# Two-layer gated graph convolution in raw Bass: one adjacency pass shared by both layers, then a paired second pass over the remaining upper tiles

A Trainium2 kernel in raw Bass, reviewed for correctness before it was run.

## The reference

~~~python
import numpy as np
import jax
import jax.numpy as jnp
def _softmax(x, axis=-1):
    return jax.nn.softmax(x, axis=axis)
def _gelu(x):
    return jax.nn.gelu(x, approximate=True)
def _silu(x):
    return jax.nn.silu(x)
def _sigmoid(x):
    return jax.nn.sigmoid(x)
def _layernorm(x, axis=-1, eps=1e-05):
    m = jnp.mean(x, axis=axis, keepdims=True)
    v = jnp.var(x, axis=axis, keepdims=True)
    return (x - m) / jnp.sqrt(v + eps)
def _scatter_add(tgt, idx, src, axis=0):
    return tgt.at[idx].add(src)
def _segment_sum(src, seg, n):
    return jax.ops.segment_sum(src, seg, n)
kernel_name = 'mk_adj_preln_d1_adj_r2_b6136f'
def setup_inputs(seed: int=0):
    np.random.seed(seed)
    _w = jnp.asarray
    def _rec_inputs():
        import jax
        import jax.numpy as jnp
        _gk = jax.random.key(seed)
        x = 0.0002141 + 1 * jax.random.normal(jax.random.fold_in(_gk, 1), (8192, 64), jnp.float32)
        _w = (1.0 + jnp.arange(8192, dtype=jnp.float32)) ** (-0.5)
        _w = _w / _w.mean()
        _pij = jnp.clip(0.000976562 * _w[:, None] * _w[None, :], 0.0, 1.0)
        _a = jax.random.uniform(jax.random.fold_in(_gk, 2), (8192, 8192)) < _pij
        _a = jnp.logical_or(_a, jnp.eye(8192, dtype=bool))
        _af = _a.astype(jnp.float32)
        _af = _af * jax.random.uniform(jax.random.fold_in(_gk, 3), (8192, 8192), jnp.float32, 0.05, 1)
        adj = _af
        return (x, adj)
    x, adj = _rec_inputs()
    def _L0_gnn_setup():
        import jax, jax.numpy as jnp
        import numpy as np
        N, D = (6144, 64)
        def _ggc(x, adj, W, wih, whh, bih, bhh):
            m = adj @ (x @ W)
            gi = m @ wih.T + bih
            gh = x @ whh.T + bhh
            i_r, i_z, i_n = jnp.split(gi, 3, axis=-1)
            h_r, h_z, h_n = jnp.split(gh, 3, axis=-1)
            r = jax.nn.sigmoid(i_r + h_r)
            z = jax.nn.sigmoid(i_z + h_z)
            n = jnp.tanh(i_n + r * h_n)
            return (1.0 - z) * n + z * x
        key = jax.random.key(seed)
        ks = jax.random.split(key, 8)
        s = 1.0 / np.sqrt(D)
        return {'x': jax.random.normal(ks[0], (N, D), jnp.float32), 'adj': jax.random.uniform(ks[1], (N, N), jnp.float32), 'W1': jax.random.normal(ks[2], (D, D), jnp.float32) * s, 'wih1': jax.random.normal(ks[3], (3 * D, D), jnp.float32) * s, 'whh1': jax.random.normal(ks[4], (3 * D, D), jnp.float32) * s, 'bih1': jnp.zeros((3 * D,), jnp.float32), 'bhh1': jnp.zeros((3 * D,), jnp.float32), 'W2': jax.random.normal(ks[5], (D, D), jnp.float32) * s, 'wih2': jax.random.normal(ks[6], (3 * D, D), jnp.float32) * s, 'whh2': jax.random.normal(ks[7], (3 * D, D), jnp.float32) * s, 'bih2': jnp.zeros((3 * D,), jnp.float32), 'bhh2': jnp.zeros((3 * D,), jnp.float32)}
    _L0_gnn_all = _L0_gnn_setup()
    _L0_gnn_in = {k: v for k, v in _L0_gnn_all.items() if k in ('W1', 'wih1', 'whh1', 'bih1', 'bhh1', 'W2', 'wih2', 'whh2', 'bih2', 'bhh2')}
    del _L0_gnn_all
    return {'x': x, 'adj': adj, 'L0_gnn_W1': _L0_gnn_in['W1'], 'L0_gnn_wih1': _L0_gnn_in['wih1'], 'L0_gnn_whh1': _L0_gnn_in['whh1'], 'L0_gnn_bih1': _L0_gnn_in['bih1'], 'L0_gnn_bhh1': _L0_gnn_in['bhh1'], 'L0_gnn_W2': _L0_gnn_in['W2'], 'L0_gnn_wih2': _L0_gnn_in['wih2'], 'L0_gnn_whh2': _L0_gnn_in['whh2'], 'L0_gnn_bih2': _L0_gnn_in['bih2'], 'L0_gnn_bhh2': _L0_gnn_in['bhh2']}
def reference(x, adj, L0_gnn_W1, L0_gnn_wih1, L0_gnn_whh1, L0_gnn_bih1, L0_gnn_bhh1, L0_gnn_W2, L0_gnn_wih2, L0_gnn_whh2, L0_gnn_bih2, L0_gnn_bhh2):
    import jax
    import jax.numpy as jnp
    def _L0_gnn_ref(x, adj, W1, wih1, whh1, bih1, bhh1, W2, wih2, whh2, bih2, bhh2):
        import jax, jax.numpy as jnp
        import numpy as np
        N, D = (6144, 64)
        def _ggc(x, adj, W, wih, whh, bih, bhh):
            m = adj @ (x @ W)
            gi = m @ wih.T + bih
            gh = x @ whh.T + bhh
            i_r, i_z, i_n = jnp.split(gi, 3, axis=-1)
            h_r, h_z, h_n = jnp.split(gh, 3, axis=-1)
            r = jax.nn.sigmoid(i_r + h_r)
            z = jax.nn.sigmoid(i_z + h_z)
            n = jnp.tanh(i_n + r * h_n)
            return (1.0 - z) * n + z * x
        h = jax.nn.relu(_ggc(x, adj, W1, wih1, whh1, bih1, bhh1))
        return jax.nn.relu(_ggc(h, adj, W2, wih2, whh2, bih2, bhh2))
    h = jnp.maximum(_layernorm(x, axis=-1), 0.0)
    x = x + _L0_gnn_ref(h, adj, L0_gnn_W1, L0_gnn_wih1, L0_gnn_whh1, L0_gnn_bih1, L0_gnn_bhh1, L0_gnn_W2, L0_gnn_wih2, L0_gnn_whh2, L0_gnn_bih2, L0_gnn_bhh2)
    return x
_drawn_inputs = setup_inputs
def setup_inputs(seed=0):
    import zlib
    import numpy as np
    out = dict(_drawn_inputs(seed))
    spreads = {'L0_gnn_bih1': (0.0, 0.328),
     'L0_gnn_bhh1': (0.0, 0.573),
     'L0_gnn_bih2': (0.0, 0.33),
     'L0_gnn_bhh2': (0.0, 0.543)}
    factors = {}
    for name, (base, spread) in spreads.items():
        noise = np.random.default_rng([zlib.crc32(name.encode()), seed]).standard_normal(out[name].shape)
        drawn = base * np.exp(spread * noise) if base else spread * noise
        out[name] = jnp.asarray(drawn.astype(out[name].dtype))
    for name, factor in factors.items():
        out[name] = (out[name] * factor).astype(out[name].dtype)
    return out
~~~

## The kernel

A first version; none has passed the check yet.

The kernel computes layer norm, two GRU-style graph convolutions over an 8192×8192 adjacency, and the residual, with five hand-synchronised engines. While layer 1 sweeps row block t, tiles left of the diagonal also feed layer 2 through a 128-wide stationary holding Y2 and Y1, and the diagonal and next-column tiles are held until the new Y2 exists. The second pass reads only the remaining upper tiles, pairing row j with row 14−j so that every trip has 14 tiles. Gate work for finished rows is spread between the tile products of the following trip.

~~~python
import concourse.bass as bass
from concourse import mybir
from contextlib import ExitStack
def adjacency_gru_two_layers(nc: bass.Bass, adj: bass.AP, x: bass.AP, consts: bass.AP, out: bass.AP):
    fp32, bf16 = mybir.dt.float32, mybir.dt.bfloat16
    ALU, ACT, AX = mybir.AluOpType, mybir.ActivationFunctionType, mybir.AxisListType
    N, D = 8192, 64
    P = 128
    BLK = 512
    NB = N // BLK
    C = BLK // P
    FAR = NB - 2
    RING = FAR // 2
    STAGES = 2
    TILES = NB * NB
    PAIRS = FAR // 2
    Q = 4
    BQ = NB // Q
    EPS = 1e-5
    Y2, Y1 = slice(0, D), slice(D, 2 * D)
    LO, HI = slice(0, D), slice(D, 2 * D)
    WG = [slice(0, 256), slice(256, 512)]
    BIAS = [slice(512, 768), slice(768, 1024)]
    BHH = [slice(1024, 1152), slice(1152, 1280)]
    W = [slice(1280, 1344), slice(1344, 1408)]
    IDENT = slice(1408, 1536)
    ctx = ExitStack()
    with ctx:
        def sb(name, shape, dt=fp32):
            return ctx.enter_context(nc.sbuf_tensor(name, shape, dt))
        def pb(name, shape):
            return ctx.enter_context(nc.psum_tensor(name, shape, fp32))
        def sem(name):
            return ctx.enter_context(nc.semaphore(name))
        cst = sb("cst", [P, 1536])
        eps = sb("eps", [P, 1])
        zeros = sb("zeros", [P, BLK], bf16)
        y = sb("y", [P, NB, C, 2 * D])
        feat = sb("feat", [P, NB, BLK])
        h_tok = sb("h_tok", [P, NB * C, D])
        ring = sb("ring", [P, RING, C, BLK])
        near = sb("near", [P, 2, C, BLK])
        diag = sb("diag", [P, C, BLK])
        stage = sb("stage", [P, STAGES, C, 2 * D])
        cat = sb("cat", [P, BLK])
        m_sum = sb("m_sum", [P, BLK])
        m_up = sb("m_up", [P, BLK])
        m_diag_up = sb("m_diag_up", [P, BLK])
        gates = sb("gates", [P, C, 256])
        rz = sb("rz", [P, C, 2 * D])
        n_pre = sb("n_pre", [P, C, D])
        n_gate = sb("n_gate", [P, C, D])
        h_mix = sb("h_mix", [P, C, D])
        h_new = sb("h_new", [P, C, D])
        hT_new = sb("hT_new", [D, BLK])
        y2_new = sb("y2_new", [P, C, D])
        x_blk = sb("x_blk", [P, C, D])
        ln_stat = sb("ln_stat", [P, Q, 3, BQ * C])
        ln_sq = diag[:, :, :].rearrange("p c (k d) -> p (c k) d", d=D)
        acc_low = pb("acc_low", [P, BLK])
        acc_up = pb("acc_up", [P, BLK])
        acc_a = pb("acc_a", [P, BLK])
        acc_b = pb("acc_b", [P, BLK])
        g_ps = pb("g_ps", [P, C, 256])
        t_ps = pb("t_ps", [P, BLK])
        y_ps = pb("y_ps", [P, C, D])
        consts_in = sem("consts_in")
        x_in = [sem(f"x_in{k}") for k in range(Q)]
        zeros_set = sem("zeros_set")
        eps_set = sem("eps_set")
        x_squared = sem("x_squared")
        x_centred = sem("x_centred")
        squares_summed = sem("squares_summed")
        std_ready = sem("std_ready")
        h0_ready = sem("h0_ready")
        h0_transposed = sem("h0_transposed")
        h0T_copied = sem("h0T_copied")
        y1_multiplied = sem("y1_multiplied")
        y1_copied = sem("y1_copied")
        ring_in = [sem(f"ring_in{k}") for k in range(RING)]
        near_in = sem("near_in")
        diag_in = sem("diag_in")
        stage_ready = sem("stage_ready")
        tile_done = sem("tile_done")
        up_read = sem("up_read")
        low_read = sem("low_read")
        up_moved = sem("up_moved")
        low_moved = sem("low_moved")
        diag_moved = sem("diag_moved")
        cat_h = sem("cat_h")
        cat_m = sem("cat_m")
        gates_done = sem("gates_done")
        gates_ready = sem("gates_ready")
        rz_ready = sem("rz_ready")
        n_pre_ready = sem("n_pre_ready")
        n_ready = sem("n_ready")
        h_new_ready = sem("h_new_ready")
        hT_done = sem("hT_done")
        hT_ready = sem("hT_ready")
        h_kept = sem("h_kept")
        y2_done = sem("y2_done")
        y2_new_ready = sem("y2_new_ready")
        y2_ready = sem("y2_ready")
        diag_m2_done = sem("diag_m2_done")
        near_m2_done = sem("near_m2_done")
        diag_m2_moved = sem("diag_m2_moved")
        near_m2_moved = sem("near_m2_moved")
        held_read = sem("held_read")
        x_blk_in = sem("x_blk_in")
        x_blk_used = sem("x_blk_used")
        out_ready = sem("out_ready")
        out_written = sem("out_written")
        dve_step = sem("dve_step")
        sp_passed = sem("sp_passed")
        pool_passed = sem("pool_passed")
        dve_passed = sem("dve_passed")
        block = ctx.enter_context(nc.Block())
        def within(v, low, high):
            if isinstance(v, int):
                return v
            return nc.s_assert_within(v, low, high, skip_runtime_bounds_check_because="the branch taken bounds it")
        @block.sync
        def _(sp):
            sp.dma_start(h_tok[:, 0:BQ * C, :], x[:, 0:BQ * C, :]).then_inc(x_in[0], 16)
            sp.dma_start(cst[:, :], consts).then_inc(consts_in, 16)
            for k in range(1, Q):
                part = slice(k * BQ * C, (k + 1) * BQ * C)
                sp.dma_start(h_tok[:, part, :], x[:, part, :]).then_inc(x_in[k], 16)
            for q in range(RING):
                sp.dma_start(ring[:, q], adj[0, q]).then_inc(ring_in[q], 16)
            with sp.Fori(0, NB) as t:
                for q in range(FAR):
                    if q == RING:
                        slot = sp.snap(t & 1)
                        sp.wait_ge(held_read, t)
                        sp.sem_inc(sp_passed, 1)
                        sp.dma_start(near[:, slot], adj[t, NB - 1]).then_inc(near_in, 16)
                        sp.dma_start(diag[:, :, :], adj[t, NB - 2]).then_inc(diag_in, 16)
                    done = sp.snap(NB * t + q + 1)
                    if q < RING:
                        sp.wait_ge(tile_done, done)
                        sp.sem_inc(sp_passed, 1)
                        sp.dma_start(ring[:, q], adj[t, q + RING]).then_inc(ring_in[q], 16)
                    else:
                        with sp.If(t < NB - 1):
                            row = sp.snap(within(t + 1, 1, NB - 1))
                            sp.wait_ge(tile_done, done)
                            sp.sem_inc(sp_passed, 1)
                            sp.dma_start(ring[:, q - RING], adj[row, q - RING]).then_inc(ring_in[q - RING], 16)
                        with sp.Else():
                            sp.wait_ge(tile_done, done)
                            sp.sem_inc(sp_passed, 1)
                            sp.dma_start(ring[:, q - RING], adj[0, q - RING]).then_inc(ring_in[q - RING], 16)
            def load_again(j, q, done, least=0):
                s = q % RING
                row_a = sp.snap(within(FAR - j, 0, NB - 1))
                if least > q:
                    sp.wait_ge(tile_done, done)
                    sp.sem_inc(sp_passed, 1)
                    sp.dma_start(ring[:, s], adj[row_a, q]).then_inc(ring_in[s], 16)
                    return
                def row_b():
                    row = sp.snap(within(j, 0, q))
                    col = sp.snap(within(q - j, 0, q))
                    sp.wait_ge(tile_done, done)
                    sp.sem_inc(sp_passed, 1)
                    sp.dma_start(ring[:, s], adj[row, col]).then_inc(ring_in[s], 16)
                if q >= PAIRS - 1:
                    row_b()
                    return
                with sp.If(j > q):
                    sp.wait_ge(tile_done, done)
                    sp.sem_inc(sp_passed, 1)
                    sp.dma_start(ring[:, s], adj[row_a, q]).then_inc(ring_in[s], 16)
                with sp.Else():
                    row_b()
            with sp.Fori(0, PAIRS) as j:
                for q in range(FAR):
                    done = sp.snap(TILES + FAR * j + q + 1)
                    if q < RING:
                        load_again(j, q + RING, done)
                    else:
                        with sp.If(j < PAIRS - 1):
                            load_again(within(j + 1, 1, PAIRS - 1), q - RING, done, 1)
                        with sp.Else():
                            sp.wait_ge(tile_done, done)
                            sp.sem_inc(sp_passed, 1)
                            sp.dma_start(ring[:, q - RING], adj[PAIRS, q - RING]).then_inc(ring_in[q - RING], 16)
        @block.gpsimd
        def _(pool):
            def stage_first(s, t, need):
                b = s % STAGES
                if s == NB - 2:
                    g, split = t + 1, NB - 1
                elif s == NB - 1:
                    g, split = t, None
                else:
                    g, split = t + 2 + s, NB - 2 - s
                if split is None or isinstance(t, int):
                    g = g if isinstance(g, int) else pool.snap(g)
                    need()
                    pool.tensor_copy(stage[:, b, :, Y1], y[:, g, :, Y1]).then_inc(stage_ready, 1)
                    return
                with pool.If(t < split):
                    gu = pool.snap(within(g, 0, NB - 1))
                    need()
                    pool.tensor_copy(stage[:, b, :, Y1], y[:, gu, :, Y1]).then_inc(stage_ready, 1)
                with pool.Else():
                    gl = pool.snap(within(g - NB, 0, NB - 1))
                    need()
                    pool.tensor_copy(stage[:, b, :, :], y[:, gl, :, :]).then_inc(stage_ready, 1)
            def stage_again(s, j, need, least=0):
                b = s % STAGES
                if least > s:
                    ga = pool.snap(within(NB - j + s, 0, NB - 1))
                    need()
                    pool.tensor_copy(stage[:, b, :, Y2], y[:, ga, :, Y2]).then_inc(stage_ready, 1)
                    return
                if s >= PAIRS - 1:
                    need()
                    pool.tensor_copy(stage[:, b, :, Y2], y[:, s + 2, :, Y2]).then_inc(stage_ready, 1)
                    return
                with pool.If(j > s):
                    ga = pool.snap(within(NB - j + s, 0, NB - 1))
                    need()
                    pool.tensor_copy(stage[:, b, :, Y2], y[:, ga, :, Y2]).then_inc(stage_ready, 1)
                with pool.Else():
                    need()
                    pool.tensor_copy(stage[:, b, :, Y2], y[:, s + 2, :, Y2]).then_inc(stage_ready, 1)
            def keep_h(row, count):
                at = pool.snap(row * C) if not isinstance(row, int) else row * C
                pool.wait_ge(hT_ready, count)
                pool.sem_inc(pool_passed, 1)
                pool.tensor_copy(feat[LO, row], hT_new[:, :])
                pool.tensor_copy(h_tok[:, bass.ds(at, C), :], h_new[:, :, :]).then_inc(h_kept, 1)
            def cat_hidden(row, count):
                pool.wait_ge(gates_done, count)
                pool.sem_inc(pool_passed, 1)
                pool.tensor_copy(cat[LO, :], feat[LO, row]).then_inc(cat_h, 1)
            pool.memset(eps[:, :], EPS).then_inc(eps_set, 1)
            pool.memset(zeros[:, :], 0.0).then_inc(zeros_set, 1)
            pool.wait_ge(y1_copied, NB)
            for s in range(STAGES):
                stage_first(s, 0, lambda: None)
            with pool.Fori(0, NB) as t:
                for s in range(NB):
                    n = s + STAGES
                    done = pool.snap(NB * t + s + 1)
                    def need():
                        pool.wait_ge(tile_done, done)
                        pool.sem_inc(pool_passed, 1)
                    if n == FAR - 1:
                        pool.wait_ge(y2_ready, t)
                        pool.sem_inc(pool_passed, 1)
                    if n < NB:
                        stage_first(n, t, need)
                    else:
                        with pool.If(t < NB - 1):
                            stage_first(n - NB, within(t + 1, 1, NB - 1), need)
                    if s == FAR - 4:
                        with pool.If(t >= 1):
                            keep_h(pool.snap(within(t - 1, 0, NB - 2)), t)
                    if s == FAR - 2:
                        cat_hidden(t, t)
            keep_h(NB - 1, NB)
            pool.wait_ge(h_kept, NB)
            cat_hidden(NB - 1, NB)
            pool.wait_ge(tile_done, TILES)
            for s in range(STAGES):
                pool.tensor_copy(stage[:, s, :, Y2], y[:, s + 2, :, Y2]).then_inc(stage_ready, 1)
            with pool.Fori(0, PAIRS) as j:
                for s in range(FAR):
                    n = s + STAGES
                    done = pool.snap(TILES + FAR * j + s + 1)
                    def need():
                        pool.wait_ge(tile_done, done)
                        pool.sem_inc(pool_passed, 1)
                    if n < FAR:
                        if n == FAR - 1:
                            pool.wait_ge(y2_ready, NB)
                        stage_again(n, j, need)
                    else:
                        with pool.If(j < PAIRS - 1):
                            stage_again(n - FAR, within(j + 1, 1, PAIRS - 1), need, 1)
                        with pool.Else():
                            need()
                            pool.tensor_copy(stage[:, n - FAR, :, Y2], y[:, PAIRS + 2 + n - FAR, :, Y2])\
                                .then_inc(stage_ready, 1)
                    if s == 0:
                        cat_hidden(pool.snap(within(FAR - j, PAIRS, FAR)), NB + 1 + 2 * j)
                    if s == 6:
                        cat_hidden(j, NB + 2 + 2 * j)
            first = TILES + FAR * PAIRS
            for s in range(STAGES, PAIRS):
                pool.wait_ge(tile_done, first + s - STAGES + 1)
                pool.tensor_copy(stage[:, s % STAGES, :, Y2], y[:, PAIRS + 2 + s, :, Y2]).then_inc(stage_ready, 1)
            cat_hidden(PAIRS, NB + 1 + 2 * PAIRS)
        @block.tensor
        def _(pe):
            def halves(acc, st, cols, tile, first=False):
                for c in range(C):
                    half = (LO, HI)[c % 2]
                    last = pe.matmul(acc[half, :], st[:, c, cols], tile[:, c, :], start=first and c < 2, stop=True,
                                     skip_group_check=True)
                return last
            def full(acc, st, tile):
                for c in range(C):
                    last = pe.matmul(acc[:, :], st[:, c, :], tile[:, c, :], start=False, stop=True,
                                     skip_group_check=True)
                return last
            def clear(acc):
                pe.matmul(acc[:, :], zeros[:, 0:P], zeros[:, :], start=True, stop=True)
            def gate_products(layer, count):
                pe.wait_ge(cat_h, count)
                pe.wait_ge(cat_m, count)
                for c in range(C):
                    last = pe.matmul(g_ps[:, c, :], cat[:, c * P:(c + 1) * P], cst[:, WG[layer]], start=True,
                                     stop=True)
                last.then_inc(gates_done, 1)
            def transpose_h(count):
                pe.wait_ge(h_new_ready, count)
                for c in range(C):
                    last = pe.matmul(t_ps[LO, c * P:(c + 1) * P], h_new[:, c, :], cst[:, IDENT], start=True, stop=True)
                last.then_inc(hT_done, 1)
            def new_y2(count):
                pe.wait_ge(hT_ready, count)
                for c in range(C):
                    last = pe.matmul(y_ps[:, c, :], hT_new[:, c * P:(c + 1) * P], cst[LO, W[1]], start=True,
                                     stop=True)
                last.then_inc(y2_done, 1)
            def held_diag(count):
                pe.wait_ge(y2_new_ready, count)
                halves(acc_b, y2_new, slice(0, D), diag, first=True).then_inc(diag_m2_done, 1)
            def held_near(parity):
                halves(acc_a, y2_new, slice(0, D), near[:, parity], first=True).then_inc(near_m2_done, 1)
            pe.wait_ge(consts_in, 16)
            t_banks, y_banks = (t_ps, acc_low), (y_ps, acc_up[:, 0:C * D].rearrange("p (c d) -> p c d", d=D))
            def transpose_h0(b):
                pe.wait_ge(h0_ready, b // BQ + 1)
                for c in range(C):
                    last = pe.matmul(t_banks[b % 2][LO, c * P:(c + 1) * P], h_tok[:, b * C + c, :], cst[:, IDENT], start=True, stop=True)
                last.then_inc(h0_transposed, 1)
            transpose_h0(0)
            for b in range(NB):
                if b + 1 < NB:
                    if b >= 1:
                        pe.wait_ge(h0T_copied, b)
                    transpose_h0(b + 1)
                pe.wait_ge(h0T_copied, b + 1)
                if b >= 2:
                    pe.wait_ge(y1_copied, b - 1)
                for c in range(C):
                    last = pe.matmul(y_banks[b % 2][:, c, :], feat[LO, b, c * P:(c + 1) * P], cst[LO, W[0]],
                                     start=True, stop=True)
                last.then_inc(y1_multiplied, 1)
            pe.wait_ge(zeros_set, 1)
            pe.wait_ge(y1_copied, NB)
            def held_work(q, t, parity, layer_count):
                if q == 0:
                    gate_products(0, layer_count)
                elif q == 4:
                    transpose_h(layer_count)
                elif q == 5:
                    new_y2(layer_count)
                elif q == 6:
                    held_diag(layer_count)
            with pe.Fori(0, NB // 2) as u:
                for parity in range(2):
                    t = pe.snap(2 * u + parity)
                    pe.wait_ge(up_read, t)
                    clear(acc_up)
                    pe.wait_ge(low_read, t)
                    clear(acc_low)
                    for q in range(FAR):
                        s, slot = q % STAGES, ring[:, q % RING]
                        pe.wait_ge(stage_ready, NB * t + q + 1)
                        pe.wait_ge(ring_in[q % RING], 32 * t + 16 * (q // RING + 1))
                        with pe.If(t < NB - 2 - q):
                            halves(acc_up, stage[:, s], Y1, slot).then_inc(tile_done, 1)
                        with pe.Else():
                            full(acc_low, stage[:, s], slot).then_inc(tile_done, 1)
                        if q in (0, 4, 5, 6):
                            if parity:
                                held_work(q, t, parity, t)
                            else:
                                with pe.If(u >= 1):
                                    held_work(q, t, parity, t)
                        if q == 6:
                            with pe.If(u >= 1):
                                held_near(parity)
                    pe.wait_ge(stage_ready, NB * t + NB - 1)
                    pe.wait_ge(near_in, 16 * t + 16)
                    with pe.If(t < NB - 1):
                        halves(acc_up, stage[:, 0], Y1, near[:, parity]).then_inc(tile_done, 1)
                    with pe.Else():
                        full(acc_low, stage[:, 0], near[:, parity]).then_inc(tile_done, 1)
                    pe.wait_ge(stage_ready, NB * t + NB)
                    pe.wait_ge(diag_in, 16 * t + 16)
                    pe.wait_ge(held_read, t)
                    halves(acc_a, stage[:, 1], Y1, diag, first=True).then_inc(tile_done, 1)
            for q in (0, 4, 5, 6):
                held_work(q, NB, 0, NB)
            held_near(0)
            def row_products(q, n_items, uses):
                pe.wait_ge(stage_ready, n_items)
                pe.wait_ge(ring_in[q % RING], uses)
            gate_products(1, NB + 1)
            with pe.Fori(0, PAIRS) as j:
                for acc, free in ((acc_up, up_read), (acc_low, low_read)):
                    pe.wait_ge(free, NB + j)
                    clear(acc)
                for q in range(FAR):
                    row_products(q, TILES + FAR * j + q + 1, 32 * NB + 32 * j + 16 * (q // RING + 1))
                    if q >= PAIRS - 1:
                        halves(acc_up, stage[:, q % STAGES], Y2, ring[:, q % RING]).then_inc(tile_done, 1)
                    else:
                        with pe.If(j > q):
                            halves(acc_low, stage[:, q % STAGES], Y2, ring[:, q % RING]).then_inc(tile_done, 1)
                        with pe.Else():
                            halves(acc_up, stage[:, q % STAGES], Y2, ring[:, q % RING]).then_inc(tile_done, 1)
                    if q == 0:
                        with pe.If(j >= 1):
                            gate_products(1, NB + 2 * j)
                    if q == 6:
                        with pe.If(j >= 1):
                            gate_products(1, NB + 1 + 2 * j)
            pe.wait_ge(up_read, NB + PAIRS)
            clear(acc_up)
            for q in range(PAIRS):
                row_products(q, TILES + FAR * PAIRS + q + 1, 32 * NB + 32 * PAIRS + 16)
                halves(acc_up, stage[:, q % STAGES], Y2, ring[:, q % RING]).then_inc(tile_done, 1)
                if q == 0:
                    gate_products(1, NB + 2 * PAIRS)
                if q == 4:
                    gate_products(1, NB + 1 + 2 * PAIRS)
            gate_products(1, NB + 2 + 2 * PAIRS)
        @block.scalar
        def _(act):
            def copy_h0T(b):
                act.wait_ge(h0_transposed, b + 1)
                act.activation(feat[LO, b], (t_ps, acc_low)[b % 2][LO, :], ACT.Copy).then_inc(h0T_copied, 1)
            def copy_y1(b):
                act.wait_ge(y1_multiplied, b + 1)
                src = y_ps if b % 2 == 0 else acc_up[:, 0:C * D].rearrange("p (c d) -> p c d", d=D)
                act.activation(y[:, b, :, Y1], src[:, :, :], ACT.Copy).then_inc(y1_copied, 1)
            act.wait_ge(eps_set, 1)
            for k in range(Q):
                part = slice(k * BQ * C, (k + 1) * BQ * C)
                act.wait_ge(x_centred, k + 1)
                act.activation(ln_sq[:, (k % 2) * BQ * C:(k % 2 + 1) * BQ * C, :], h_tok[:, part, :],
                               ACT.Square).then_inc(x_squared, 1)
                act.wait_ge(squares_summed, k + 1)
                act.activation(ln_stat[:, k, 2, :], ln_stat[:, k, 2, :], ACT.Sqrt, bias=eps[:, :], scale=1.0 / D)\
                    .then_inc(std_ready, 1)
                if k >= 1:
                    for b in range((k - 1) * BQ, k * BQ):
                        copy_h0T(b)
                        copy_y1(b)
            for b in range((Q - 1) * BQ, NB):
                copy_h0T(b)
                copy_y1(b)
            def gate_functions(count):
                act.wait_ge(gates_ready, count)
                act.activation(rz[:, :, :], gates[:, :, 0:2 * D], ACT.Sigmoid).then_inc(rz_ready, 1)
                act.wait_ge(n_pre_ready, count)
                act.activation(n_gate[:, :, :], n_pre[:, :, :], ACT.Tanh).then_inc(n_ready, 1)
            with act.Fori(0, NB) as t:
                act.wait_ge(tile_done, NB * t + NB - 1)
                act.activation(m_up[HI, :], acc_up[LO, :], ACT.Copy).then_inc(up_moved, 1)
                act.activation(feat[HI, t], acc_low[LO, :], ACT.Copy).then_inc(low_moved, 1)
                act.wait_ge(tile_done, NB * t + NB)
                act.activation(m_diag_up[HI, :], acc_a[LO, :], ACT.Copy).then_inc(diag_moved, 1)
                gate_functions(t + 1)
                act.wait_ge(h_kept, t)
                act.wait_ge(hT_done, t + 1)
                act.activation(hT_new[:, :], t_ps[LO, :], ACT.Copy).then_inc(hT_ready, 1)
                act.wait_ge(diag_m2_done, t + 1)
                act.activation(m_up[HI, :], acc_b[LO, :], ACT.Copy).then_inc(diag_m2_moved, 1)
                with act.If(t >= 1):
                    act.wait_ge(near_m2_done, t)
                    act.activation(m_diag_up[HI, :], acc_a[LO, :], ACT.Copy).then_inc(near_m2_moved, 1)
            def finish_row(row, count, order):
                at = row * C if isinstance(row, int) else act.snap(row * C)
                act.wait_ge(x_blk_used, order)
                act.dma_start(x_blk[:, :, :], x[:, bass.ds(at, C), :]).then_inc(x_blk_in, 16)
                gate_functions(count)
                act.wait_ge(out_ready, order + 1)
                act.dma_start(out[:, bass.ds(at, C), :], h_new[:, :, :]).then_inc(out_written, 16)
            finish_row(NB - 1, NB + 1, 0)
            with act.Fori(0, PAIRS) as j:
                act.wait_ge(tile_done, TILES + FAR * j + FAR)
                act.activation(m_up[HI, :], acc_low[LO, :], ACT.Copy).then_inc(low_moved, 1)
                act.activation(m_diag_up[HI, :], acc_up[LO, :], ACT.Copy).then_inc(up_moved, 1)
                finish_row(act.snap(within(FAR - j, PAIRS, FAR)), NB + 2 + 2 * j, 2 * j + 1)
                finish_row(j, NB + 3 + 2 * j, 2 * j + 2)
            act.wait_ge(tile_done, TILES + FAR * PAIRS + PAIRS)
            act.activation(m_diag_up[HI, :], acc_up[LO, :], ACT.Copy).then_inc(up_moved, 1)
            finish_row(PAIRS, NB + 2 + 2 * PAIRS, 2 * PAIRS + 1)
            act.wait_ge(out_written, 16 * NB)
        @block.vector
        def _(dve):
            class Chain:
                n = 0
            def step(ins):
                Chain.n += 1
                ins.then_inc(dve_step, 1)
                dve.wait_ge(dve_step, Chain.n)
            def new_chain():
                Chain.n = 0
                dve.sem_clear(dve_step)
            for k in range(Q):
                part = h_tok[:, k * BQ * C:(k + 1) * BQ * C, :]
                mean, rstd, var = (ln_stat[:, k, r, :] for r in range(3))
                dve.wait_ge(x_in[k], 16)
                step(dve.tensor_reduce(mean, part, AX.X, ALU.add))
                step(dve.tensor_scalar(mean, mean, 1.0 / D, None, ALU.mult))
                dve.tensor_tensor(part, part, mean.unsqueeze(2).to_broadcast([P, BQ * C, D]), ALU.subtract)\
                    .then_inc(x_centred, 1)
                dve.wait_ge(x_squared, k + 1)
                dve.tensor_reduce(var, ln_sq[:, (k % 2) * BQ * C:(k % 2 + 1) * BQ * C, :], AX.X, ALU.add)\
                    .then_inc(squares_summed, 1)
                dve.wait_ge(std_ready, k + 1)
                step(dve.reciprocal(rstd, var))
                dve.scalar_tensor_tensor(out=part, in0=part, scalar=0.0,
                                         in1=rstd.unsqueeze(2).to_broadcast([P, BQ * C, D]),
                                         op0=ALU.max, op1=ALU.mult).then_inc(h0_ready, 1)
            dve.wait_ge(consts_in, 16)
            for layer in range(2):
                rz_bias = cst[:, BIAS[layer].start:BIAS[layer].start + 2 * D]
                step(dve.tensor_tensor(rz_bias, rz_bias, cst[:, BHH[layer]], ALU.add))
            def new_state(layer, row, count):
                at = row * C if isinstance(row, int) else dve.snap(row * C)
                h = h_tok[:, bass.ds(at, C), :]
                dve.wait_ge(gates_done, count)
                dve.tensor_tensor(gates[:, :, :], g_ps[:, :, :],
                                  cst[:, BIAS[layer]].unsqueeze(1).to_broadcast([P, C, 256]), ALU.add)\
                    .then_inc(gates_ready, 1)
                dve.wait_ge(rz_ready, count)
                step(dve.tensor_tensor(n_pre[:, :, :], rz[:, :, 0:D], gates[:, :, 3 * D:4 * D], ALU.mult))
                dve.tensor_tensor(n_pre[:, :, :], n_pre[:, :, :], gates[:, :, 2 * D:3 * D], ALU.add)\
                    .then_inc(n_pre_ready, 1)
                dve.wait_ge(n_ready, count)
                step(dve.tensor_tensor(h_mix[:, :, :], h, n_gate[:, :, :], ALU.subtract))
                step(dve.tensor_tensor(h_mix[:, :, :], h_mix[:, :, :], rz[:, :, D:2 * D], ALU.mult))
                step(dve.tensor_tensor(h_mix[:, :, :], h_mix[:, :, :], n_gate[:, :, :], ALU.add))
            def add_held(acc, up, moved, count, row):
                dve.wait_ge(moved, count)
                step(dve.tensor_tensor(m_sum[HI, :], acc[HI, :], up[HI, :], ALU.add))
                return dve.tensor_tensor(feat[HI, row], m_sum[HI, :], feat[HI, row], ALU.add)
            with dve.Fori(0, NB) as t:
                new_chain()
                dve.wait_ge(up_moved, t + 1)
                ins = dve.tensor_tensor(m_sum[HI, :], acc_up[HI, :], m_up[HI, :], ALU.add)
                ins.then_inc(up_read, 1)
                dve.wait_ge(up_read, t + 1)
                dve.wait_ge(low_moved, t + 1)
                ins = dve.tensor_tensor(m_sum[HI, :], acc_low[HI, :], m_sum[HI, :], ALU.add)
                ins.then_inc(low_read, 1)
                dve.wait_ge(low_read, t + 1)
                dve.wait_ge(diag_moved, t + 1)
                step(dve.tensor_tensor(m_sum[HI, :], acc_a[HI, :], m_sum[HI, :], ALU.add))
                dve.wait_ge(gates_done, t)
                dve.tensor_tensor(cat[HI, :], m_sum[HI, :], m_diag_up[HI, :], ALU.add).then_inc(cat_m, 1)
                new_state(0, t, t + 1)
                dve.wait_ge(h_kept, t)
                dve.tensor_scalar(h_new[:, :, :], h_mix[:, :, :], 0.0, None, ALU.max).then_inc(h_new_ready, 1)
                dve.wait_ge(y2_done, t + 1)
                dve.tensor_copy(y2_new[:, :, :], y_ps[:, :, :]).then_inc(y2_new_ready, 1)
                dve.tensor_copy(y[:, t, :, Y2], y_ps[:, :, :]).then_inc(y2_ready, 1)
                step(add_held(acc_b, m_up, diag_m2_moved, t + 1, t))
                with dve.If(t >= 1):
                    add_held(acc_a, m_diag_up, near_m2_moved, t, dve.snap(within(t - 1, 0, NB - 2)))\
                        .then_inc(held_read, 1)
                with dve.Else():
                    dve.sem_inc(held_read, 1)
                dve.wait_ge(held_read, t + 1)
            def finish_row(row, count, order):
                dve.wait_ge(cat_m, count)
                new_state(1, row, count)
                if not (isinstance(order, int) and order == 0):
                    dve.wait_ge(out_written, 16 * order)
                dve.wait_ge(x_blk_in, 16 * order + 16)
                ins = dve.scalar_tensor_tensor(out=h_new[:, :, :], in0=h_mix[:, :, :], scalar=0.0,
                                               in1=x_blk[:, :, :], op0=ALU.max, op1=ALU.add)
                ins.then_inc(out_ready, 1)
                dve.wait_ge(out_ready, order + 1)
                dve.sem_inc(x_blk_used, 1)
            new_chain()
            dve.tensor_copy(cat[HI, :], feat[HI, NB - 1]).then_inc(cat_m, 1)
            finish_row(NB - 1, NB + 1, 0)
            with dve.Fori(0, PAIRS) as j:
                new_chain()
                row_a = dve.snap(within(FAR - j, PAIRS, FAR))
                dve.wait_ge(low_moved, NB + 1 + j)
                dve.tensor_tensor(m_sum[HI, :], acc_low[HI, :], m_up[HI, :], ALU.add).then_inc(low_read, 1)
                dve.wait_ge(low_read, NB + 1 + j)
                dve.tensor_tensor(cat[HI, :], m_sum[HI, :], feat[HI, row_a], ALU.add).then_inc(cat_m, 1)
                dve.wait_ge(cat_m, NB + 2 + 2 * j)
                dve.wait_ge(up_moved, NB + 1 + j)
                dve.tensor_tensor(m_sum[HI, :], acc_up[HI, :], m_diag_up[HI, :], ALU.add).then_inc(up_read, 1)
                dve.wait_ge(up_read, NB + 1 + j)
                finish_row(row_a, NB + 2 + 2 * j, 2 * j + 1)
                dve.tensor_tensor(cat[HI, :], m_sum[HI, :], feat[HI, j], ALU.add).then_inc(cat_m, 1)
                finish_row(j, NB + 3 + 2 * j, 2 * j + 2)
            new_chain()
            dve.wait_ge(up_moved, NB + 1 + PAIRS)
            step(dve.tensor_tensor(m_sum[HI, :], acc_up[HI, :], m_diag_up[HI, :], ALU.add))
            dve.tensor_tensor(cat[HI, :], m_sum[HI, :], feat[HI, PAIRS], ALU.add).then_inc(cat_m, 1)
            finish_row(PAIRS, NB + 2 + 2 * PAIRS, 2 * PAIRS + 1)
def kernel(**inputs):
    import numpy as np
    import concourse.bacc as bacc
    from concourse.bass_utils import run_bass_kernel_spmd
    N, D, P, BLK = 8192, 64, 128, 512
    NB, C = N // BLK, BLK // P
    a = {k: np.asarray(v) for k, v in inputs.items()}
    adj = a["adj"].reshape(NB, BLK, NB, C, P)
    adj_tiles = np.empty((NB, NB, P, C, BLK), adj.dtype)
    for i in range(NB):
        order = [(i + 2 + s) % NB for s in range(NB)]
        adj_tiles[i] = adj[i][:, order].transpose(1, 3, 2, 0)
    x_tok = np.ascontiguousarray(a["x"].reshape(NB * C, P, D).transpose(1, 0, 2))
    consts = np.zeros((P, 1536), np.float32)
    for layer in range(2):
        name = "L0_gnn_%s" + str(layer + 1)
        whh, wih = a[name % "whh"].T, a[name % "wih"].T
        at = 256 * layer
        consts[0:D, at:at + 2 * D] = whh[:, 0:2 * D]
        consts[D:P, at:at + 2 * D] = wih[:, 0:2 * D]
        consts[D:P, at + 2 * D:at + 3 * D] = wih[:, 2 * D:]
        consts[0:D, at + 3 * D:at + 4 * D] = whh[:, 2 * D:]
        at = 512 + 256 * layer
        consts[:, at:at + 3 * D] = a[name % "bih"]
        consts[:, at + 3 * D:at + 4 * D] = a[name % "bhh"][2 * D:]
        consts[:, 1024 + 128 * layer:1024 + 128 * (layer + 1)] = a[name % "bhh"][0:2 * D]
        consts[0:D, 1280 + D * layer:1280 + D * (layer + 1)] = a[name % "W"]
    consts[:, 1408:1536] = np.eye(P, dtype=np.float32)
    nc = bacc.Bacc("TRN2", target_bir_lowering=False, num_devices=1)
    arrays = {"adj_tiles": adj_tiles, "x_tok": x_tok, "consts": consts}
    args = [nc.dram_tensor(k, v.shape, mybir.dt.from_np(v.dtype), kind="ExternalInput").ap() for k, v in arrays.items()]
    args.append(nc.dram_tensor("out_tok", (P, NB * C, D), mybir.dt.float32, kind="ExternalOutput").ap())
    adjacency_gru_two_layers(nc, *args)
    got = run_bass_kernel_spmd(nc, [arrays], core_ids=[0]).results[0]["out_tok"]
    return np.ascontiguousarray(got.transpose(1, 0, 2)).reshape(N, D)
~~~

## The check

The check is the build for the chip, then a run in the instruction-level simulator with its race detector on. The run must end, and the outputs must be finite and agree with the reference within bounds. The ways it can end:

A. it passes
B. a data race: two accesses to the same memory (SBUF, PSUM or DRAM) that nothing orders, a PSUM bank conflict among them
C. a semaphore race: a wait that different increments can meet, or an increment or clear that is not ordered with a wait and can change what the wait sees
D. deadlock or hang: instructions wait on each other for ever, whether the build finds the cycle, the simulator stops, or the run times out
E. NaN or inf turns up in an output or on the way
F. wrong values: finite, but they differ from the reference by more than the check allows
G. a read of memory that was never written or still holds another tile's data, or an access out of bounds
H. the build refuses the kernel: no space, an operand or instruction that the hardware rules do not allow, or a check of the builder such as low-precision accumulation
I. the chip stops the program with an error

## The review, before the run

**Space and layout.** The SBUF tensors add up to about 198,400 bytes per partition, under the roughly 208 KiB usable. PSUM takes eight banks, two of them for `g_ps`. `adj_tiles[i, s]` holds column block (i+2+s)%16, which agrees with `stage_first`, `near` (s=15) and `diag` (s=14). The gate columns, biases and W slices in `consts` match the reference.

**Setup.** `ln_sq` aliases `diag`. The first `diag` load follows `tile_done`, which follows `y1_copied` and `squares_summed`, so it is safe. The alternating `t_banks` and `y_banks` are guarded by `h0T_copied` and `y1_copied`.

**First pass.**
- Ring slots: two loads of 16 per trip match `32 * t + 16 * (q // RING + 1)`. Each reload waits for the `tile_done` of the previous use.
- `near` and `diag`: the reload waits `held_read >= t`. That follows `held_diag` and `held_near` in PE trip t at q=6, while tiles 7 to 13 are already requested. There is no cycle.
- `acc_up` and `acc_low`: ACT reads LO, DVE reads HI after `up_moved`/`low_moved`, and `clear` waits for `up_read`/`low_read`.
- The diagonal product into `acc_a` is guarded by `held_read`. `acc_b` is guarded through `y2_new_ready`.
- `m_up` and `m_diag_up` are each written twice per trip. The next trip's `tile_done` implies `near_in`, hence `held_read`, hence DVE's last read.
- `hT_new` and `h_new` are guarded by `h_kept`. `cat` is guarded by `gates_done`. `y2_ready` is waited for before item 13, the only item that needs block t−1.
- `dve_step` is cleared only after every step has been waited for. The `If` branch with an extra step comes last in the trip.
- Accumulation flags: `clear` sets the bits over the whole bank, and `first=True` starts each half once. The PSUM page's rule about clearing per bank and quadrant, from the Trainium skill, is respected.

**Second pass, tiles.** Row 14−j takes items q<j and row j takes the rest. `load_again`, `stage_again` and the PE branches agree. `stage_ready` continues from 256.

**Second pass, gates: the least trusted place.** Pool runs this in trip j:
`if s == 0: cat_hidden(pool.snap(within(FAR - j, PAIRS, FAR)), NB + 1 + 2 * j)`
`if s == 6: cat_hidden(j, NB + 2 + 2 * j)`

`cat_hidden` blocks Pool on `pool.wait_ge(gates_done, count)`. The same Pool queue stages the tiles.

Counting `gates_done` on PE: trips t=1..15 give 15, the tail after the loop gives 16, and `gate_products(1, NB + 1)` gives 17. In the paired loop both calls sit under `pe.If(j >= 1)`, so trip 0 adds none. Value 18 arrives only in PE trip 1, after its q=0 tile.

Working j=0 through:
- At s=0 Pool waits for 17, which is met. It writes row 14's hidden half, and `cat_h` becomes 18.
- By s=6 Pool has staged items 0 to 8, so `stage_ready` is 256+9 = 265. It then waits for `gates_done >= 18`.
- PE runs tiles q=0..8, so `tile_done` is 265. At q=9 it waits for `stage_ready >= 266`.
- Only Pool can supply item 9, and Pool is waiting for a gate product that PE issues after tile 13.

No other engine breaks the cycle. ACT waits for `tile_done` 270 before `low_moved`. DVE waits for `low_moved` 17 before it can write row 14's `cat_m`. SP waits for `tile_done` 266.

Moving the PE call earlier would not help alone, because row 14−j's `cat_m` requires all 14 tiles of trip j. Pool's hidden copies are one trip too early relative to PE's deferred products. The s=0 wait has the same defect for j≥1: it wants 17+2j, which PE reaches only at q=6 of trip j.

**Output path.** `x_blk_used`, `x_blk_in`, `out_ready` and `out_written` are counted consistently per order.

**Numerics.** All data products are fp32. Only the zero operand of `clear` is bf16. No NaN source was found.

Chances: A 2%, B 3%, C 2%, D 88%, E 0.5%, F 1%, G 1%, H 2%, I 0.5%.

Forecast: D

## The result

The version deadlocked.

~~~text
DeadlockException: Deadlock detected!
simulate(): machine quiescent with 8 timeline(s) still parked — deadlock:
  core 0 I-1450: parked on SemWait { wait: SyncWait { sync_type: semaphore, id: 134, ant_name: Some("gates_done"), wait_mode: sem_ge_reg, wait_value: None, wait_reg: Some("Pool_tmp_1447") }, receive_overhead_ns: 8 }
  core 0 I-2562: parked on SemWait { wait: SyncWait { sync_type: semaphore, id: 125, ant_name: Some("stage_ready"), wait_mode: sem_ge_reg, wait_value: None, wait_reg: Some("PE_tmp_2559") }, receive_overhead_ns: 12 }
  core 0 I-2807: parked on SemWait { wait: SyncWait { sync_type: semaphore, id: 126, ant_name: Some("tile_done"), wait_mode: sem_ge_reg, wait_value: None, wait_reg: Some("Activation_tmp_2804") }, receive_overhead_ns: 8 }
  core 0 I-2808: parked on DeviceAcquire { device: Engine { engine: Activation, component: WAIT_STAGE }, role: OTHER, parts: DeviceParts { mask: 65535, mode: 0 } }
  core 0 I-3034: parked on SemWait { wait: SyncWait { sync_type: semaphore, id: 130, ant_name: Some("low_moved"), wait_mode: sem_ge_reg, wait_value: None, wait_reg: Some("DVE_tmp_3031") }, receive_overhead_ns: 7 }
  core 0 I-3038: parked on DeviceAcquire { device: Engine { engine: DVE, component: WAIT_STAGE }, role: OTHER, parts: DeviceParts { mask: 65535, mode: 0 } }
  core 0 I-3304: parked on DeviceAcquire { device: Engine { engine: Activation, component: WAIT_STAGE }, role: OTHER, parts: DeviceParts { mask: 65535, mode: 0 } }
  core 0 I-508: parked on SemWait { wait: SyncWait { sync_type: semaphore, id: 126, ant_name: Some("tile_done"), wait_mode: sem_ge_reg, wait_value: None, wait_reg: Some("SP_tmp_505") }, receive_overhead_ns: 0 }
  Core 0: PE waits for PL, PL waits for PE.
  The program has branches, so an instruction said to be still to come may never run.
  Core 0: PE is stuck at I-2562 (EventSemaphore, just before kernel.py:303): stage_ready (Sem125) is 265 and must be >= 266. PL I-1313 (TensorCopy, kernel.py:226) adds 1 on each pass of its loop, and PL is stuck in that loop at I-1450; 25 more instructions would add to it.
  Core 0: PL is stuck at I-1450 (EventSemaphore, just before kernel.py:239): gates_done (Sem134) is 17 and must be >= 18. PE I-2436 (Matmult, kernel.py:317) adds 1 on each pass of its loop, and PE is stuck in that loop at I-2562; 4 more instructions would add to it.
  Core 0: ACT is stuck at I-2807 (Activation, kernel.py:492): tile_done (Sem126) is 265 and must be >= 270. PE I-2418 (Matmult, kernel.py:303) adds 1 on each pass of its loop, and PE is stuck in that loop at I-2562; 26 more instructions would add to it.
[cut]
~~~

## The repair

A later version passed the same check. Against the failing version:

~~~diff
--- before.py
+++ after.py
@@ -286,14 +286,17 @@
                             need()
                             pool.tensor_copy(stage[:, n - FAR, :, Y2], y[:, PAIRS + 2 + n - FAR, :, Y2])\
                                 .then_inc(stage_ready, 1)
-                    if s == 0:
+                    if s == 2:
+                        with pool.If(j >= 1):
+                            cat_hidden(pool.snap(within(j - 1, 0, PAIRS - 1)), NB + 2 * j)
+                    if s == 9:
                         cat_hidden(pool.snap(within(FAR - j, PAIRS, FAR)), NB + 1 + 2 * j)
-                    if s == 6:
-                        cat_hidden(j, NB + 2 + 2 * j)
             first = TILES + FAR * PAIRS
             for s in range(STAGES, PAIRS):
                 pool.wait_ge(tile_done, first + s - STAGES + 1)
                 pool.tensor_copy(stage[:, s % STAGES, :, Y2], y[:, PAIRS + 2 + s, :, Y2]).then_inc(stage_ready, 1)
+                if s == 4:
+                    cat_hidden(PAIRS - 1, NB + 2 * PAIRS)
             cat_hidden(PAIRS, NB + 1 + 2 * PAIRS)
         @block.tensor
         def _(pe):
@@ -594,6 +597,7 @@
                 dve.wait_ge(low_moved, NB + 1 + j)
                 dve.tensor_tensor(m_sum[HI, :], acc_low[HI, :], m_up[HI, :], ALU.add).then_inc(low_read, 1)
                 dve.wait_ge(low_read, NB + 1 + j)
+                dve.sem_inc(dve_passed, 1)
                 dve.tensor_tensor(cat[HI, :], m_sum[HI, :], feat[HI, row_a], ALU.add).then_inc(cat_m, 1)
                 dve.wait_ge(cat_m, NB + 2 + 2 * j)
                 dve.wait_ge(up_moved, NB + 1 + j)
~~~

## Which parts matter

Each of these was run through the same check:

- only the part of the repair at lines 289 to 292 (from `if s == 0:`) of the failing version: deadlocked, as before
- only the part of the repair at lines 297 to 297 (from `cat_hidden(PAIRS, NB + 1 + 2 * PAIRS)`) of the failing version: deadlocked, as before
- only the part of the repair at lines 597 to 597 (from `dve.tensor_tensor(cat[HI, :], m_sum[HI, :], feat[HI, row_a], ALU.add).`) of the failing version: deadlocked, as before
- the repair without its part at lines 289 to 292 (from `if s == 0:`) of the failing version: deadlocked, as before
- the repair without its part at lines 297 to 297 (from `cat_hidden(PAIRS, NB + 1 + 2 * PAIRS)`) of the failing version: deadlocked, as before
- the repair without its part at lines 597 to 597 (from `dve.tensor_tensor(cat[HI, :], m_sum[HI, :], feat[HI, row_a], ALU.add).`) of the failing version: passed the check

## Why

**The fault.** In the paired loop, Pool both stages tiles and copies the hidden half into `cat`, on one in-order queue. Two copies wait for gate products that lie too far ahead on PE:

- `if s == 0:` runs `cat_hidden(pool.snap(within(FAR - j, PAIRS, FAR)), NB + 1 + 2 * j)`, which waits for `gates_done` 17+2j.
- `if s == 6:` runs `cat_hidden(j, NB + 2 + 2 * j)`, which waits for 18+2j.

**What PE has produced.** First-pass trips t=1 to 15 give 15 increments of `gates_done`. The held work after that loop gives 16, and `gate_products(1, NB + 1)` gives 17. In the paired loop both gate calls sit under `pe.If(j >= 1)`, so trip 0 adds nothing. Value 18 comes after the q=0 tile of trip 1.

**Trip j=0, in code order.**

- Pool: the two items before the loop, then items 2 to 8 at s=0 to 6, take `stage_ready` to 256+9 = 265. At s=0 the wait for 17 is met. At s=6, after item 8, comes the wait for 18. Item 9 is staged at s=7, after that wait.
- PE: tiles q=0 to 8 take `tile_done` to 265. Then comes the wait for `stage_ready` 266. The product that gives `gates_done` 18 stands after tiles 9 to 13 and after the first tile of trip 1.

So Pool waits for a gate product that PE issues later than its present wait. PE waits for an item that Pool stages later than its own. The tool prints these numbers: `stage_ready (Sem125) is 265 and must be >= 266` and `gates_done (Sem134) is 17 and must be >= 18`. ACT, waiting for `tile_done` 270 = 256+14, is behind PE. DVE, parked on `low_moved`, is behind ACT.

By count the s=0 wait would also block for j≥1. Pool would have staged items 0 to 2, while the product it needs follows PE's q=6 tile. The run stopped in trip 0, so this was not run.

**What the repair does.** The part at lines 289 to 292 moves both copies.

- The copy for row 14−j goes to s=9 of the same trip, with items up to 11 staged. Its value, 17+2j, comes after PE's q=6 tile, or before the loop for j=0.
- The copy for row j goes to s=2 of the next trip, as `cat_hidden(pool.snap(within(j - 1, 0, PAIRS - 1)), NB + 2 * j)`. Its value, 16+2j, comes after that trip's q=0 tile.

The order of rows in `cat` is unchanged: 14, 0, 13, 1 and so on.

The delay leaves row 6 without a trip, so the part at line 297 adds `cat_hidden(PAIRS - 1, NB + 2 * PAIRS)` in the tail. Without it `cat_h` ends the loop at 17+7+6 = 30. PE's tail product at q=4 then waits for `cat_h` 31. Pool's last call, `cat_hidden(PAIRS, NB + 1 + 2 * PAIRS)`, waits for `gates_done` 31 before it raises `cat_h`. That is a second cycle, by count.

The runs agree. Either part alone deadlocked, and the repair without either deadlocked. The two together, without the DVE line, passed. They cure the fault: each `cat_hidden` wait in the paired loop and the tail now names a product that PE reaches with items already staged.

`dve.sem_inc(dve_passed, 1)` has nothing to do with it. Alone it left the deadlock, and the repair without it passed. No printed line waits on `dve_passed`.

**Not settled.** The two moves in the first part were not run apart. The printed results do not say where the partial repairs stopped. By count s=9 is not the only workable place: item 6, the last that PE needs before its q=6 product, is staged at s=4 (not run).

## On a chip

It would hang on a chip as well, because the cycle follows from the order of the Pool and PE streams and does not depend on timing. This rests on the code and on the Trainium skill's page "Debugging Trainium Hangs", which lists unsatisfiable semaphore waits as a cause of kernel hangs and describes the timeout that ends them; no chip run is shown.

## The review in hindsight

The review was right in letter and cause. The deciding step was to count `gates_done` on PE up to the paired loop (15, 16, 17), to see that trip 0 adds nothing under `pe.If(j >= 1)`, and to set that beside what Pool had staged by s=6. Its 265, 266, 17, 18 and 270 are the tool's numbers.

One sentence is loose: "Pool's hidden copies are one trip too early relative to PE's deferred products." That fits only the copy of row j at s=6, which the repair moved to the next trip. The copy of row 14−j was, for j≥1, too early within its own trip, and the repair moved it from s=0 to s=9 of the same trip. The review's own figure, 17+2j reached "only at q=6 of trip j", already showed this.

It also did not follow the delayed copy to the end of the loop, where one row is left over and the tail needs a further copy.

## What to carry to other kernels

When one in-order queue both feeds a consumer and waits for something that consumer produces, write down how many items have been fed at each such wait and how many the consumer needs before it produces the awaited value. Do this for the first trip separately if the consumer's work is skipped there, as under `pe.If(j >= 1)`. When such work is moved a trip later, count the increments after the loop too: here the loop part of the repair without the tail copy still deadlocked.
